# A change to a kernel

A Trainium2 kernel in Tile. Each change is traced through the code before it is run; then its result is given, and at the end why.

## The inputs

From the reference program:

~~~python
kernel_name = 'mk_decoder_postln_d1_seqx_r2_0d2d95'
~~~

The reference program's inputs, by name, type and shape:

~~~text
x: float32 [8, 512, 512]
ctx_1024: float32 [8, 512, 512]
mask_BxS2_bf1: bool [8, 512]
L0_attn_ln_w: float32 [512]
L0_attn_ln_b: float32 [512]
L0_attn_in_proj_w: float32 [512, 2048]
L0_attn_conv_w: float32 [1024, 4]
L0_attn_conv_b: float32 [1024]
L0_attn_x_proj_w: float32 [1024, 64]
L0_attn_dt_proj_w: float32 [32, 1024]
L0_attn_dt_proj_b: float32 [1024]
L0_attn_A_log: float32 [1024, 16]
L0_attn_D_param: float32 [1024]
L0_attn_out_proj_w: float32 [1024, 512]
L0_attn_res_scale: float32 [1]
L0_xattn_Wq: float32 [512, 512]
L0_xattn_bq: float32 [512]
L0_xattn_Wk: float32 [512, 512]
L0_xattn_bk: float32 [512]
L0_xattn_Wv: float32 [512, 512]
L0_xattn_bv: float32 [512]
L0_xattn_Wo: float32 [512, 512]
L0_xattn_bo: float32 [512]
L0_ffn_wg: float32 [32, 512]
L0_ffn_w1: float32 [32, 512, 512]
L0_ffn_w2: float32 [32, 512, 512]
L0_ffn_w3: float32 [32, 512, 512]
L0_ffn_sw1: float32 [512, 512]
L0_ffn_sw2: float32 [512, 512]
L0_ffn_sw3: float32 [512, 512]
~~~

## The kernel

This version passes the check below. Parts that the changes do not touch are left out, as marked.

~~~python
from contextlib import ExitStack
from itertools import chain
import concourse.bass as bass
import concourse.tile as tile
from concourse import mybir
from concourse.masks import make_identity
F32 = mybir.dt.float32
I32 = mybir.dt.int32
U8 = mybir.dt.uint8
AF = mybir.ActivationFunctionType
ALU = mybir.AluOpType
AX = mybir.AxisListType
PSUM = bass.MemoryType.PSUM
DRAM = bass.MemoryType.DRAM
P = 128
B, S, D = 8, 512, 512
DC = D // P
EPS = 1e-5
LN_EXP = "natural_log_exp_and_others"
DI = 1024
NST = 16
RANK = 32
CC = DI // P
T = 256
NT_ = T // P
NG = NST // 4
NQ = 4
QP = P // NQ
NB = 4
NPB = 3
HS = S // 2
NH = 16
HD = 32
SC = S // P
E = 32
K = 4
G = 8
EG = E // G
LG = 4
N = B * S
CAP = int(1.25 * N * K / E)
SLOTS = E * CAP
CJ = CAP // P
HALF = CAP // 2
COLS = (256, 224, HALF, 288)
ROW = D + E + 1
def layernorm(nc, pool, tiles, outs, name, wait=lambda part: part, then=None):
    n = len(tiles)
    mv = pool.tile([P, n, 2], F32, tag=f"{name}mv")
    for j, t in enumerate(tiles):
        st = pool.tile([P, 6], F32, tag=f"{name}st")
        nc.vector.bn_stats(st, t)
        nc.vector.bn_aggr(mv[:, j, :], st)
    v = pool.tile([P, n], F32, tag=f"{name}v")
    nc.vector.tensor_scalar(v, mv[:, :, 1], EPS, None, ALU.add)
    def roots():
        r = pool.tile([P, n], F32, tag=f"{name}r")
        nc.scalar.activation(r, v, AF.Ln)
        nc.scalar.activation(r, r, AF.Exp, scale=-0.5)
        def scaled():
            m = pool.tile([P, n], F32, tag=f"{name}m")
            nc.vector.tensor_tensor(m, v, r, ALU.mult)
            nc.vector.tensor_tensor(m, m, r, ALU.mult)
            nc.vector.tensor_scalar(m, m, -0.5, 1.5, ALU.mult, ALU.add)
            nc.vector.tensor_tensor(r, r, m, ALU.mult)
            less = pool.tile([P, n], F32, tag=f"{name}less")
            nc.vector.scalar_tensor_tensor(less, mv[:, :, 0], -1.0, r, ALU.mult, ALU.mult)
            for j, (t, o) in enumerate(zip(tiles, outs)):
                nc.scalar.activation(o, t, AF.Identity, bias=less[:, j : j + 1], scale=r[:, j : j + 1])
            if then:
                then()
        return wait(scaled)
    return wait(roots)
def layers(ctx, tc, a, x1d, filld, based, xbuf, arm):
    nc = tc.nc
    mp = ctx.enter_context(tc.tile_pool(name="l_mamba", bufs=1))
    bcp = ctx.enter_context(tc.tile_pool(name="l_bc", bufs=2 * NST // NG))
    cp = ctx.enter_context(tc.tile_pool(name="l_const", bufs=1))
    sm = ctx.enter_context(tc.tile_pool(name="l_small", bufs=2))
    gm = ctx.enter_context(tc.tile_pool(name="l_gate", bufs=1))
    p1 = ctx.enter_context(tc.tile_pool(name="l_p1", bufs=1))
    p2 = ctx.enter_context(tc.tile_pool(name="l_p2", bufs=2))
    p3 = ctx.enter_context(tc.tile_pool(name="l_p3", bufs=2))
    dp = ctx.enter_context(tc.tile_pool(name="l_dram", bufs=2, space=DRAM))
    psm = ctx.enter_context(tc.tile_pool(name="l_psm", bufs=2, space=PSUM))
    psy = ctx.enter_context(tc.tile_pool(name="l_psy", bufs=1, space=PSUM))
    pss = ctx.enter_context(tc.tile_pool(name="l_pss", bufs=2, space=PSUM))
    pso = ctx.enter_context(tc.tile_pool(name="l_pso", bufs=1, space=PSUM))
    ident = cp.tile([P, P], F32, name="l_ident")
    make_identity(nc, ident)
    def const(name, shape, src):
        t = cp.tile(shape, F32, name=f"l_{name}")
        nc.sync.dma_start(t, src)
        return t
    def rows(w):
        return w.rearrange("(c p) f -> p c f", p=P)
    def pieces():
# ... lines 98 to 107 left out
        for n, src in enumerate(order + [None]):
            nxt = None
            if src is not None:
                nxt = mp.tile([P, 4 * 2 * P], F32, tag="wm", name="wm", bufs=3).rearrange(
# ... lines 112 to 117 left out
    def begun(it):
        first = next(it)
        return chain([first], it)
    x0 = mp.tile([P, NT_, D], F32, tag="xt", name="xt")
# ... lines 122 to 128 left out
    w_dt = cp.tile([2 * RANK, DI], F32, name="l_w_dt")
# ... lines 130 to 135 left out
    bq = cp.tile([P, DC], F32, name="l_bq")
    bk = cp.tile([P, DC], F32, name="l_bk")
    bv = cp.tile([P, DC], F32, name="l_bv")
    wg = cp.tile([P, DC, E], F32, name="l_wg")
    aneg = cp.tile([P, CC, NQ, NG], F32, name="l_aneg")
    conv_tail = cp.tile([P, CC, 3], F32, name="l_conv_tail")
    state = cp.tile([P, CC // 2, NG, 2, NB], F32, name="l_state")
    nothing = cp.tile([P, NB, 1], F32, name="l_nothing")
    nc.gpsimd.memset(nothing, 0.0)
    das = [mp.tile([P, NB, T + 1], F32, name=f"l_da{i}") for i in range(2)]
    for da in das:
        nc.gpsimd.memset(da[:, :, 0:1], 0.0)
    ones = cp.tile([P, P], F32, name="l_ones")
    nc.gpsimd.memset(ones, 1.0)
    fold = cp.tile([P, QP], F32, name="l_fold")
# ... lines 151 to 155 left out
    before = cp.tile([P, P], F32, name="l_before")
# ... lines 157 to 159 left out
    lower = cp.tile([P, G, G], F32, name="l_lower")
# ... lines 161 to 169 left out
    masked = cp.tile([P, SC, E + K], F32, name="l_masked")
    nc.gpsimd.memset(masked[:, :, E:], -2.0)
    tops = cp.tile([P, SC, 8], F32, name="l_tops")
    first = cp.tile([P, E], F32, name="l_first")
    nc.gpsimd.iota(first, pattern=[[CAP, E]], base=-SLOTS, channel_multiplier=0, allow_small_or_imprecise_dtypes=True)
    first = first.unsqueeze(1).to_broadcast([P, SC, E])
    taken = cp.tile([P, SC + 1, E], F32, name="l_taken")
    nc.gpsimd.memset(taken, 0.0)
    qas, kas = [], []
    for i in range(NPB):
        qas.append(cp.tile([P, S], F32, name=f"l_qa{i}"))
        kas.append(cp.tile([P, S + HS], F32, name=f"l_ka{i}"))
# ... lines 182 to 184 left out
    va = cp.tile([P, SC, NH // 2, 3 * HD], F32, name="l_va")
    nc.gpsimd.memset(va[:, :, :, HD : 2 * HD], 1.0)
    def big(tag, name):
        return p1.tile([P, SC * (ROW if tag == "s1" else D)], F32, tag=tag, name=name)
    def quad(tag, name):
        return big(tag, name)[:, 0 : DC * S].rearrange("p (c t) -> p c t", c=DC)
# ... lines 191 to 193 left out
    def clear(e):
        nc.sync.dma_start(
            xbuf[e * CAP : (e + 1) * CAP, :].rearrange("(j p) d -> p j d", p=P),
            zero.unsqueeze(1).to_broadcast([P, CJ, ROW]),
        )
# ... lines 199 to 213 left out
    left, clock = [], []
    def wait(part):
        return (clock[0] + 3 if clock else 0), part
    def behind(part):
        return (clock[0] + 3 - (clock[0] + 2) % 3 if clock else 0), part
    def settle(force=False):
        due, later = [], []
        for x in left:
            (due if force or not clock or x[0] <= clock[0] else later).append(x)
        for _, part in due:
            rest = part()
            if rest:
                later.append(rest if isinstance(rest, tuple) else (0, rest))
        left[:] = later
        return due
    def dry(force=True):
        while settle(force):
            pass
    def load_x(b, t, f):
        f["xt"] = xt = mp.tile([P, NT_, D], F32, tag="xt", name="xt")
        nc.sync.dma_start(xt, a["x"][b, t * T : (t + 1) * T, :].rearrange("(j p) d -> p j d", p=P))
    def norm_x(f):
        xt = f["xt"]
        xs = [xt[:, j, :] for j in range(NT_)]
        return layernorm(nc, sm, xs, xs, "ln1", wait)
    def flip_x(q, f):
        if q == 0:
            f["xnT"], f["xs"] = mp.tile([P, DC, T], F32, tag="xnT", name="xnT"), {}
        xn, xnT = f["xt"], f["xnT"]
        ps = psm.tile([P, 2, T], F32, tag="mm", name="ps_t")
# ... lines 244 to 247 left out
        def scaled():
            for i in range(2):
                dc = 2 * q + i
                nc.scalar.activation(
                    xnT[:, dc, :], ps[:, i, :], AF.Identity, bias=lnb[:, dc : dc + 1], scale=lnw[:, dc : dc + 1]
                )
        return scaled
    def project(f, name):
        w = next(piece)
        ps = psm.tile([P, 2, T], F32, tag="mm", name=name)
# ... lines 258 to 267 left out
    def convolve(t, q, f):
        c0 = 2 * q
        ps = project(f, "ps_x")
        def first_tap():
            xp = mp.tile([P, 2, T + 3], F32, tag="xp", name="xp")
# ... lines 273 to 279 left out
            f["xs"][q] = xs = mp.tile([P, 2, T], F32, tag="xs", name="xs", bufs=5)
# ... lines 281 to 285 left out
            def other_taps():
                for i in range(2):
                    acc = xs[:, i, :]
                    for k in range(1, 4):
                        nc.vector.scalar_tensor_tensor(
                            acc, xp[:, i, k : k + T], cw[:, c0 + i, k : k + 1], acc, ALU.mult, ALU.add
                        )
            return wait(other_taps)
        return first_tap
    def gate_x(q, f):
        if q == 0:
            f["zs"] = mp.tile([P, CC, T], F32, tag="zs", name="zs")
        ps = project(f, "ps_z")
        return lambda: nc.scalar.copy(f["zs"][:, 2 * q : 2 * q + 2, :], ps) and None
    def silu(*tiles):
        for v in tiles:
            tc.keep_in_program_order(nc.scalar.activation(v, v, AF.Silu))
        tc.keep_in_program_order(nc.scalar.preload_act_table_set(LN_EXP))
    def x_proj(f):
        psd = psm.tile([P, 2, T], F32, tag="mm", name="ps_d")
        for c in range(CC):
            nc.tensor.matmul(
                psd[0:64, 0, :], w_x[:, c, :], f["xs"][c // 2][:, c % 2, :], start=(c == 0), stop=(c == CC - 1)
            )
        def spill():
            f["xd"] = xd = mp.tile([64, T], F32, tag="xd", name="xd")
            nc.scalar.copy(xd, psd[0:64, 0, :])
            f["scr"] = scr = dp.tile([2 * NST, T], F32, tag="scr", name="scr")
            nc.sync.dma_start(scr, xd[RANK : RANK + 2 * NST, :])
        return spill
    def bcast(f, g):
        got = []
        for r0 in (g, NST + g):
            t = bcp.tile([P, T], F32, tag="bc", name="bc")
            src = f["scr"].rearrange("(n s g) t -> n g s t", n=2, s=NQ)[r0 // NST, r0 % NST]
            nc.sync.dma_start(t, src.unsqueeze(0).to_broadcast([QP, NQ, T]))
            got.append(t.unsqueeze(1).to_broadcast([P, NB, T]))
        f["bc", g] = got
    def repeat(f, q, what, jj):
        f["rep", what, q, jj] = to = mp.tile([P, 2, 2, T], F32, tag="rep", name="rep", bufs=5)
        for j in range(2):
            r0 = (2 * jj + j) * QP
            src = f["ready", q][what][r0 : r0 + QP].rearrange("c i t -> c (i t)")
            nc.sync.dma_start(
                to[:, j].rearrange("p i t -> p (i t)"), src.unsqueeze(1).to_broadcast([QP, NQ, 2 * T])
            )
    def prepare(q, f):
        ps = psm.tile([P, 2, T], F32, tag="mm", name="ps_dt")
# ... lines 334 to 338 left out
        def exponentials():
            u = mp.tile([P, 2, T], F32, tag="u", name="u")
            dt = mp.tile([P, 2, T], F32, tag="dt", name="dt")
# ... lines 342 to 346 left out
            l = mp.tile([P, 2, T + 3], F32, tag="xp", name="l")[:, :, 0:T]
            nc.scalar.activation(l, u, AF.Ln, bias=1.0)
            w = dtx = mp.tile([P, 2, T], F32, tag="dtx", name="dtx")
            nc.scalar.activation(w, u, AF.Identity, bias=1.0)
            def both():
                nc.vector.scalar_tensor_tensor(w, w, -1.0, u, ALU.add, ALU.subtract)
                nc.vector.tensor_tensor(l, l, w, ALU.subtract)
                nc.vector.tensor_tensor(dt, dt, l, ALU.add)
                nc.vector.tensor_tensor(dtx, dt, f["xs"][q], ALU.mult)
                f["ready", q] = dt, dtx
                return wait(timesD)
            def timesD():
                for i in range(2):
                    c = 2 * q + i
                    nc.scalar.activation(
                        f["xs"][q][:, i, :], f["xs"][q][:, i, :], AF.Identity, scale=dpar[:, c : c + 1]
                    )
            return wait(both)
        return exponentials
    def decays(f, q, g, jj, da):
        dt = f["rep", 0, q, jj]
        for n in range(NB):
            j, i = n // 2, n % 2
            nc.scalar.activation(
                da[:, n, 1:], dt[:, j, i, :], AF.Exp, scale=aneg[:, 2 * q + i, 2 * jj + j, g : g + 1]
            )
    def carry(t, q, g, jj):
        last = state[:, q, g, jj].unsqueeze(2)
        h = mp.tile([P, NB, T + 1], F32, tag="h", name="h", bufs=6)
        nc.scalar.copy(h[:, :, 0:1], last if t else nothing)
        return h
    def steps_in(f, q, g, jj, h):
        dtx = f.pop(("rep", 1, q, jj)) if g == NG - 1 else f["rep", 1, q, jj]
        nc.vector.tensor_tensor(
            h[:, :, 1:], dtx.rearrange("p j i t -> p (j i) t"), f["bc", g][0], ALU.mult
        )
    def scan(da, h):
        flat = h.rearrange("p n t -> p (n t)")
        nc.vector.tensor_tensor_scan(flat, da.rearrange("p n t -> p (n t)"), flat, 0.0, ALU.mult, ALU.add)
    def keep(t, q, g, jj, h):
        if t < S // T - 1:
            nc.scalar.copy(state[:, q, g, jj].unsqueeze(2), h[:, :, T : T + 1])
    def collect(f, q, g, jj, h):
# ... lines 390 to 394 left out
        def products():
            if g == 0:
                f["py"] = psy.tile([P, 2, T], F32, tag="py", name="py")
                nc.tensor.matmul(f["py"], ident, xs, start=True, stop=False)
            for j in range(NQ):
                nc.tensor.matmul(
                    f["py"][j * QP : (j + 1) * QP, :, :],
                    fold,
                    hs[j // 2][:, 2 * (j % 2) : 2 * (j % 2) + 2, 0:T],
                    start=False,
                    stop=g == NG - 1,
                )
        return products
    def gated(q, f):
        f["xs"].pop(q)
        pair = f["zs"][:, 2 * q : 2 * q + 2, :]
        nc.vector.tensor_tensor(pair, pair, f["py"], ALU.mult)
    def twice_x(b, t, f):
        f["o"] = o = mp.tile([P, NT_, D], F32, tag="xt", name="o")
        nc.sync.dma_start(o, a["x"][b, t * T : (t + 1) * T, :].rearrange("(j p) d -> p j d", p=P))
        nc.scalar.mul(o, o, 2.0)
    def back(half, b, t, f):
        if half == 0:
            f["po"] = [psm.tile([P, D], F32, tag="mm", name="po") for j in range(NT_)]
# ... lines 419 to 429 left out
        def norm():
            outs = [o[:, j, :] for j in range(NT_)]
            for j in range(NT_):
                nc.vector.scalar_tensor_tensor(outs[j], pos[j], rs, outs[j], ALU.mult, ALU.add)
            r0 = b * S + t * T
            to = x1d[r0 : r0 + T, :].rearrange("(j p) d -> p j d", p=P)
            return layernorm(nc, sm, outs, outs, "ln2", wait, lambda: nc.sync.dma_start(to, o))
        return wait(norm)
    loaded = {}
    def load(name):
        loaded[name] = w = p2.tile([P, DC, D], F32, tag="wa", name="wa")
        nc.sync.dma_start(w, rows(a[name]))
    def new(shape, name):
        return gm.tile([P, SC, *shape], F32, tag=name, name=name)
    def wide(t, shape):
        return t.to_broadcast([P, SC, *shape])
    def pick(b, x2t, x2T, st):
        pl = psm.tile([P, SC, E], F32, tag="mm", name="ps_l")
        for j in range(SC):
            for dc in range(DC):
                nc.tensor.matmul(
                    pl[:, j, :], x2T[:, dc, j * P : (j + 1) * P], wg[:, dc, :], start=(dc == 0), stop=(dc == DC - 1)
                )
        return wait(lambda: choose(b, x2t, pl, st))
    def choose(b, x2t, pl, st):
        m1 = new([1], "g_m1")
# ... lines 456 to 468 left out
        both = p3.tile([P, D], F32, tag="row", name="g_eq").rearrange("p (n j g h) -> p n j g h", n=2, j=SC, g=G)
# ... lines 470 to 480 left out
        nc.vector.tensor_tensor(w4, w4, kept, ALU.add)
        return wait(lambda: best(b, x2t, sc, st)) if b < B - 1 else best(b, x2t, sc, st)
    def best(b, x2t, sc, st):
        for j in range(SC):
# ... lines 485 to 492 left out
        def weights():
            nc.vector.tensor_scalar(ws, ws, 1e-9, None, ALU.add)
            nc.vector.reciprocal(ws, ws)
            nc.vector.memset(masked[:, :, E:], -2.0)
            nc.vector.tensor_tensor(sc, sc, any_, ALU.mult)
            nc.vector.tensor_tensor(x2t[:, :, D : D + E], sc, wide(ws, [E]), ALU.mult)
            nc.gpsimd.iota(
                x2t.bitcast(I32)[:, :, D + E :], pattern=[[P, SC], [0, 1]], base=b * S, channel_multiplier=1
            )
            return wait(lambda: place(any_, st))
        if b < B - 1:
            return wait(weights)
        st["place"] = weights()[1]
    def place(any_, st):
        flat = any_.rearrange("p j e -> p (j e)")
        pbn = psm.tile([P, 2, SC * E], F32, tag="mm", name="ps_b")
        pb, pn = pbn[:, 0, :], pbn[:, 1, :]
        nc.tensor.matmul(pb, before, flat, start=True, stop=True)
        nc.tensor.matmul(pn, ones, flat, start=True, stop=True)
        return wait(lambda: locate(any_, pb, pn, st))
    def locate(any_, pb, pn, st):
        for j in range(SC):
# ... lines 515 to 527 left out
        st["dest"] = dest = gm.tile([P, SC, K], I32, tag="g_dest", name="dest")
        nc.vector.tensor_scalar(dest, tops[:, :, 0:K], -1.0, None, ALU.add)
        if not clock:
            many, more, at = (taken[:, j, :] for j in (SC, 1, 2))
            nc.vector.tensor_scalar(more, many, float(2 * COLS[1]), -1.0, ALU.is_gt, ALU.mult)
            nc.vector.tensor_scalar(at, many, float(2 * COLS[0]), 3.0, ALU.is_gt, ALU.mult)
            nc.vector.tensor_tensor(more, more, at, ALU.add)
            nc.vector.scalar_tensor_tensor(arm, many, float(2 * COLS[3]), more, ALU.is_le, ALU.add)
        if clock:
            for j in range(SC):
                send(j, st)
    def send(j, st):
        for k in range(K):
            put = nc.gpsimd.indirect_dma_start(
                out=xbuf,
                out_offset=bass.IndirectOffsetOnAxis(ap=st["dest"][:, j, k : k + 1], axis=0),
                in_=st["x2t"][:, j, :],
                in_offset=None,
                bounds_check=SLOTS - 1,
                oob_is_err=False,
            )
            tc.declare_no_dep(put.ins, group="slots", reason="other slots")
            tc.add_to_no_dep_group("slots", put.ins)
    kept = {}
    def sources(b):
        st, todo = {}, []
        def begin():
            load("Wv")
            st["cT"] = cT = quad("s2", "cT")
            nc.sync.dma_start(cT, rows(a["ctx"][b]))
            st["mk"] = mk = p1.tile([P, S], U8, tag="mk", name="mk")
            nc.sync.dma_start(mk, a["mask"][b : b + 1, :].to_broadcast([P, S]))
            kept[b] = [dp.tile([S, D], F32, tag="vd", name="vd"), dp.tile([D, S + HS], F32, tag="kd", name="kd")]
        def values(pc):
            if pc == 0:
                load("Wk")
            w, cT = loaded["Wv"], st["cT"]
            ps = dense(lambda dc: cT[:, dc, pc * P : (pc + 1) * P], lambda dc: w[:, dc, :])
            def put():
                v = p3.tile([P, D], F32, tag="row", name="v")
                nc.scalar.copy(v, ps)
                nc.sync.dma_start(kept[b][0][pc * P : (pc + 1) * P, :], v)
            return put
        def keys(oc):
            if oc == 0 and b:
                load("Wq")
            w, cT = loaded["Wk"], st["cT"]
            ps = dense(lambda dc: w[:, dc, oc * P : (oc + 1) * P], lambda dc: cT[:, dc, :])
            def put():
                k = p3.tile([P, D], F32, tag="row", name="k")
                nc.vector.scalar_tensor_tensor(k, ps, bk[:, oc : oc + 1], st["mk"], ALU.add, ALU.mult)
                nc.sync.dma_start(kept[b][1][oc * P : (oc + 1) * P, 0:S], k)
                less = p3.tile([P, D], F32, tag="row", name="less")[:, 0:HS]
                nc.vector.tensor_tensor(less, k[:, 0:HS], k[:, HS:], ALU.subtract)
                nc.sync.dma_start(kept[b][1][oc * P : (oc + 1) * P, S:], less)
            return put
        todo.append((0, begin, False))
        for j in range(SC):
            todo.append((3.4, lambda j=j: values(j), False))
        for j in range(DC):
            todo.append((3.4, lambda j=j: keys(j), False))
        return todo
    def dense(lhs, rhs, row=None):
        ps = psm.tile([P, S], F32, tag="mm", name="ps_p")
        for dc in range(DC):
            nc.tensor.matmul(ps, lhs(dc), rhs(dc), start=(dc == 0), stop=(dc == DC - 1 and row is None))
        if row is not None:
            nc.tensor.matmul(ps, ones[RANK : 2 * RANK, :], row, start=False, stop=True)
        return ps
    def units(b):
        st = {}
        todo = []
        def begin():
            if b == B - 1:
                load("Wq")
            st["x1T"] = quad("s1", "x1T")
            vd, st["kd"] = kept.pop(b)
            for pc in range(SC):
                for j in range(2):
                    nc.sync.dma_start(
                        va[:, pc, :, 2 * j * HD : (2 * j + 1) * HD],
                        vd[pc * P : (pc + 1) * P, :].rearrange("p (i j d) -> p i j d", j=2, d=HD)[:, :, j, :],
                    )
        def fetch(j):
            st["xr", j] = xr = p2.tile([P, D], F32, tag="xr", name="xr")
            nc.sync.dma_start(xr, x1d[b * S + j * P : b * S + (j + 1) * P, :])
        def flip(j):
            xr = st.pop(("xr", j))
            if j + 2 < SC:
                fetch(j + 2)
            ps = psm.tile([P, DC, P], F32, tag="mm", name="ps_tr")
            for dc in range(DC):
                nc.tensor.transpose(ps[:, dc, :], xr[:, dc * P : (dc + 1) * P], ident)
            return lambda: nc.scalar.copy(st["x1T"][:, :, j * P : (j + 1) * P], ps) and None
        def queries(oc):
            if oc == 0:
                load("Wo")
                st["qT"] = quad("s3", "qT")
            w, x1T = loaded["Wq"], st["x1T"]
            ps = dense(lambda dc: w[:, dc, oc * P : (oc + 1) * P], lambda dc: x1T[:, dc, :])
            return lambda: nc.scalar.activation(
                st["qT"][:, oc, :], ps, AF.Identity, bias=bq[:, oc : oc + 1], scale=HD**-0.5
            ) and None
        def spread(i):
            n = (b * NH // 2 + i) % NPB
            st[i] = qa, ka = qas[n], kas[n]
            for j in range(2):
                r0, r1 = (i % 2) * 2 * HD + j * HD, j * 2 * HD
                nc.sync.dma_start(qa[r1 : r1 + HD, :], st["qT"][r0 : r0 + HD, i // 2, :])
                h0 = (2 * i + j) * HD
                nc.sync.dma_start(ka[r1 : r1 + HD, :], st["kd"][h0 : h0 + HD, :])
                nc.sync.dma_start(ka[r1 + HD : r1 + HD + 1, :], filld[b : b + 1, :])
                nc.sync.dma_start(qa[r1 + HD + 1 : r1 + HD + 2, :], ka[r1 + HD + 2 : r1 + HD + 3, 0:S])
        def maximum(i, lt):
            qa, ka = st[i]
            if lt == 0:
                st["mx", i] = p2.tile([P, SC, 2], F32, tag="mx", name="mx")
            ps = pss.tile([P, 2, S], F32, tag="sc", name="ps_s")
            for j in range(2):
                r = slice(j * 2 * HD, (j + 1) * 2 * HD)
                nc.tensor.matmul(ps[:, j, :], qa[r, lt * P : (lt + 1) * P], ka[r, HS:], start=True, stop=True)
            mx = st["mx", i]
            def ramp():
                up = p2.tile([P, 2, S], F32, tag="eT", name="up")[:, :, 0:HS]
                nc.scalar.activation(up, ps[:, :, HS:], AF.Relu)
                def largest():
                    for j in range(2):
                        nc.vector.tensor_tensor_reduce(
                            up[:, j, :], ps[:, j, 0:HS], up[:, j, :], 1.0, -3e38, ALU.add, ALU.max, mx[:, lt, j : j + 1]
                        )
                return 0, largest
            return ramp
        def negate(i):
            mx = st.pop(("mx", i))
            pm = psm.tile([P, S], F32, tag="mm", name="ps_m")
            for lt in range(SC):
                nc.tensor.transpose(pm[0:2, lt * P : (lt + 1) * P], mx[:, lt, :], ident)
            def put():
                nm = p3.tile([P, D], F32, tag="row", name="nm")
                nc.scalar.mul(nm[0:2, :], pm[0:2, :], -1.0)
                for j in range(2):
                    r0 = j * 2 * HD + HD + 1
                    nc.sync.dma_start(st[i][0][r0 : r0 + 1, :], nm[j : j + 1, :])
            return put
        def weigh(i, kc):
            qa, ka = st[i]
            ps = pss.tile([P, 2, S], F32, tag="sc", name="ps_t")
            for j in range(2):
                r = slice(j * 2 * HD, (j + 1) * 2 * HD)
                nc.tensor.matmul(ps[:, j, :], ka[r, kc * P : (kc + 1) * P], qa[r, :], start=True, stop=True)
            def exponentials():
                st["eT", i, kc] = eT = p2.tile([P, 2, S], F32, tag="eT", name="eT")
                nc.scalar.activation(eT, ps, AF.Exp)
            return exponentials
        def gather(i, kc):
            if kc == 0:
                st["po"] = pso.tile([P, S], F32, tag="po", name="po")
                if i == 0:
                    st["attT"] = quad("s2", "attT")
            po, eT = st["po"], st.pop(("eT", i, kc))
            for j in range(2):
                nc.tensor.matmul(
# ... lines 690 to 697 left out
            def split():
                raw = p3.tile([P, D], F32, tag="row", name="raw")
                nc.scalar.copy(raw, po)
                if i % 2 == 0:
                    st["total"] = p1.tile([P, S], F32, tag="total", name="total")
                attT, total, oc = st["attT"], st["total"], i // 2
                for j in range(2):
                    r0, r1 = (0, HD) if j == 0 else (3 * HD, 2 * HD)
                    to = slice((i % 2) * 2 * HD + j * HD, (i % 2) * 2 * HD + (j + 1) * HD)
                    nc.sync.dma_start(attT[to, oc, :], raw[r0 : r0 + HD, :])
                    nc.sync.dma_start(total[to, :], raw[r1 : r1 + HD, :])
            return split
        def divide(oc):
            attT, total = st["attT"], st["total"]
            late = wait if oc < DC - 1 else lambda part: part
            def inverse():
                r = p3.tile([P, D], F32, tag="row", name="r")
                nc.scalar.activation(r, total, AF.Ln)
                nc.scalar.activation(r, r, AF.Exp, scale=-1.0)
                def newton():
                    nc.vector.tensor_tensor(total, total, r, ALU.mult)
                    nc.vector.scalar_tensor_tensor(total, total, -2.0, r, ALU.add, ALU.mult)
                    nc.vector.scalar_tensor_tensor(
                        attT[:, oc, :], attT[:, oc, :], -1.0, total, ALU.mult, ALU.mult
                    )
                return late(newton)
            return late(inverse)
        def output(lt):
            if lt == 0:
                st["x2t"] = big("s1", "x2t").rearrange("p (j r) -> p j r", j=SC)
                st["x2"] = [st["x2t"][:, j, 0:D] for j in range(SC)]
            xr = st.pop(("xr", lt))
            if lt + 1 < SC:
                fetch(lt + 1)
            w, attT = loaded["Wo"], st["attT"]
            pp = dense(lambda dc: attT[:, dc, lt * P : (lt + 1) * P], lambda dc: w[:, dc, :], bo)
            def add_up():
                nc.vector.tensor_tensor(st["x2"][lt], pp, xr, ALU.add)
                if lt == SC - 1:
                    return layernorm(nc, sm, st["x2"], st["x2"], "ln3")
            return add_up
        def flip2(j):
            if j == 0:
                load("sw3")
                st["x2T"] = quad("s3", "x2T")
            ps = psm.tile([P, DC, P], F32, tag="mm", name="ps_tr")
            for dc in range(DC):
                nc.tensor.transpose(ps[:, dc, :], st["x2"][j][:, dc * P : (dc + 1) * P], ident)
            return lambda: nc.scalar.copy(st["x2T"][:, :, j * P : (j + 1) * P], ps) and None
        def hidden(name, ic):
            x2T = st["x2T"]
# ... lines 749 to 752 left out
            w, hT = loaded[name], st["hT"]
            ps = dense(lambda dc: w[:, dc, ic * P : (ic + 1) * P], lambda dc: x2T[:, dc, :])
            def use():
                if name == "sw3":
                    if "silu" in st:
                        return st["silu"][0], use
                    nc.vector.tensor_tensor(hT[:, ic, :], hT[:, ic, :], ps, ALU.mult)
                    return
                nc.scalar.copy(hT[:, ic, :], ps)
                if ic == DC - 1:
                    st["silu"] = behind(lambda: st.pop("silu") and silu(hT))
                    return st["silu"]
            return use
        def shared(j):
            w, hT = loaded["sw2"], st["hT"]
            pz = dense(lambda dc: hT[:, dc, j * P : (j + 1) * P], lambda dc: w[:, dc, :])
            def out():
                z = p3.tile([P, D], F32, tag="row", name="z")
                nc.vector.tensor_tensor(z, pz, st["x2"][j], ALU.add)
                r0 = b * S + j * P
                nc.sync.dma_start(based[r0 : r0 + P, :], z)
            return out
        def add(weight, fn, *args, dry=False):
            todo.append((weight, lambda: fn(*args), dry))
        more = sources(b + 1) if b + 1 < B else []
        todo += more[:-SC]
# ... lines 779 to 781 left out
        for j in range(SC):
            todo += more[j - SC : len(more) + j - SC + 1]
            add(0.5, flip, j)
        for j in range(DC):
# ... lines 786 to 790 left out
        def max_at(m):
            if late:
                add(0.4, negate, late.pop(), dry=True)
            if m < pairs * SC:
                add(0.9, maximum, m // SC, m % SC)
                if m % SC == SC - 1:
                    late.append(m // SC)
        for m in range(ahead):
            max_at(m)
# ... lines 800 to 814 left out
        for j in range(SC):
            add(0.5, flip2, j, dry=(j == 0))
        end = b == B - 1
        if end:
            add(1.5, lambda: pick(b, st["x2t"], st["x2T"], st), dry=True)
        sends = [(0, send, j, st) for j in range(SC)]
        for ic in range(DC):
            add(3.4, hidden, "sw1", ic, dry=(ic == 0))
            if ic == 0 and not end:
                add(1.5, lambda: pick(b, st["x2t"], st["x2T"], st))
        for ic in range(DC):
            add(3.4, hidden, "sw3", ic)
            if end and ic == 0:
                add(0.5, lambda: st["place"]())
            if ic == 1 and end:
                for part in sends:
                    add(*part)
# ... lines 832 to 834 left out
    def biases():
        nc.vector.tensor_scalar(bq, bq, HD**-0.5, None, ALU.mult)
        mu8 = p3.tile([P, D], F32, tag="row", name="mu8").bitcast(U8)[0:B, 0:S]
        nc.sync.dma_start(mu8, a["mask"])
        fl = p3.tile([P, D], F32, tag="row", name="fl")
# ... lines 840 to 842 left out
        less = p3.tile([P, D], F32, tag="row", name="less")[0:B, 0:HS]
        nc.vector.tensor_tensor(less, fl[0:B, 0:HS], fl[0:B, HS:], ALU.subtract)
        nc.sync.dma_start(filld[:, S:], less)
        rep = p3.tile([P, D], F32, tag="row", name="rep")
        psb = psm.tile([P, D], F32, tag="mm", name="ps_bo")
# ... lines 848 to 852 left out
        row = p3.tile([P, D], F32, tag="row", name="bo")[0:1, :]
# ... lines 854 to 858 left out
    def do(fn, *args, first=False):
        if first:
            dry(False)
        rest = fn(*args)
        settle()
        if rest:
            left.append(rest if isinstance(rest, tuple) else (0, rest))
    def finish_silu(*tiles):
        if not clock:
            dry()
        silu(*tiles)
    def work(k):
        front = 6.9 if k in (2, 3) else 3.4 if 4 <= k < 8 or k in (12, 14, 17, 20, 23) else 1.0 if k in (11, 25) else 0.0
        return 1.2 + front
# ... lines 873 to 900 left out
        after = chunks[i + 1] if i + 1 < len(chunks) else None
# ... lines 902 to 913 left out
            def part(fn, *args, first=False):
                parts.append((do, fn, *args, first))
# ... lines 916 to 946 left out
            def run(m):
                clock[0] += 1
                settle()
                for x in thirds[m]:
                    if x[0] is do:
                        do(*x[1:-1], first=x[-1])
                    else:
                        x[0](*x[1:])
# ... lines 955 to 1009 left out
def experts(ctx, tc, a, xbuf, based, arm):
    nc = tc.nc
    cp = ctx.enter_context(tc.tile_pool(name="e_const", bufs=1))
    wp = ctx.enter_context(tc.tile_pool(name="e_w", bufs=2))
    p2 = ctx.enter_context(tc.tile_pool(name="e_p2", bufs=2))
    psx = ctx.enter_context(tc.tile_pool(name="e_psx", bufs=3, space=PSUM))
    psy = ctx.enter_context(tc.tile_pool(name="e_psy", bufs=2, space=PSUM))
    pst = ctx.enter_context(tc.tile_pool(name="e_pst", bufs=2, space=PSUM))
    pso = ctx.enter_context(tc.tile_pool(name="e_pso", bufs=1, space=PSUM))
    ident = cp.tile([P, P], F32, name="e_ident")
    make_identity(nc, ident)
    FH = D // 2
    def load(e):
        got = {}
        got["x"] = xe = p2.tile([P, CJ, ROW], F32, tag="xe", name="xe", bufs=3)
        start = nc.sync.dma_start if e else nc.scalar.dma_start
        nc.sync.dma_start(xe, xbuf[e * CAP : (e + 1) * CAP, :].rearrange("(j p) d -> p j d", p=P))
        for n in ("w1", "w3", "w2"):
            got[n] = w = wp.tile([P, DC, D], F32, tag=n, name=n)
            start(w, a[n][e].rearrange("(c p) f -> p c f", p=P))
        return got
    def A(w, i, j):
        return w[:, 2 * j : 2 * j + 2, i * FH : (i + 1) * FH]
    def BW(w, j, k):
        return w[:, 2 * j : 2 * j + 2, k * FH : (k + 1) * FH]
    def B(x, j, k):
        return x[:, 2 * j : 2 * j + 2, k * HALF : (k + 1) * HALF]
    def room_w(got, n):
        s1, s2, s4 = (wp.tile([P, 2, FH], F32, tag=f"{n}s{i}", name="s", bufs=1 if n == "hT" else 2) for i in (1, 2, 4))
        got[n, "s"] = s1, s2, A(got[n], 1, 0), s4
    def sums_w(got, n):
        w = got[n]
        s1, s2, _, s4 = got[n, "s"]
        for o, x, y, op in (
            (s1, A(w, 1, 0), A(w, 1, 1), ALU.add),
            (s2, s1, A(w, 0, 0), ALU.subtract),
            (A(w, 1, 0), A(w, 0, 0), A(w, 1, 0), ALU.subtract),
            (s4, A(w, 0, 1), s2, ALU.subtract),
        ):
            nc.vector.tensor_tensor(o, x, y, op)
            yield
    def sums_w13(got):
        for n in ("w1", "w3"):
            for i, _ in enumerate(sums_w(got, n)):
                if i % 2:
                    yield
    def flip(got, j, copy=nc.vector.tensor_copy):
        ps = pst.tile([P, D], F32, tag="tr", name="ps_t")
        for dc in range(DC):
            nc.tensor.transpose(ps[:, dc * P : (dc + 1) * P], got["x"][:, j, dc * P : (dc + 1) * P], ident)
        to = got["xT"].rearrange("p c (k t) -> p c k t", k=2)[:, :, :, j * P // 2 : (j + 1) * P // 2]
        copy(to, ps.rearrange("p (c t k) -> p c k t", c=DC, k=2))
    def sums_x(got):
        x = got["xT"]
        t1, t2, t4 = (p2.tile([P, 2, HALF], F32, tag=f"t{i}", name="t") for i in (1, 2, 4))
        got["t"] = t1, t2, B(x, 0, 1), t4
        nc.vector.tensor_tensor(t1, B(x, 0, 1), B(x, 0, 0), ALU.subtract)
        nc.vector.tensor_tensor(t2, B(x, 1, 1), t1, ALU.subtract)
        nc.vector.tensor_tensor(B(x, 0, 1), B(x, 1, 1), B(x, 0, 1), ALU.subtract)
        nc.vector.tensor_tensor(t4, B(x, 1, 0), t2, ALU.subtract)
    def room_w2(got):
        got["t2"] = [wp.tile([P, 2, FH], F32, tag=f"w2t{i}", name="t", bufs=1) for i in range(4)]
    def sums_w2(got):
        w = got["w2"]
        t1, t2, t3, t4 = got["t2"]
        for o, x, y in (
            (t1, BW(w, 0, 1), BW(w, 0, 0)),
            (t2, BW(w, 1, 1), t1),
            (t3, BW(w, 1, 1), BW(w, 0, 1)),
            (t4, BW(w, 1, 0), t2),
        ):
            nc.vector.tensor_tensor(o, x, y, ALU.subtract)
            yield
    def product(ps, w, r, x, more=False):
        cols = ps.shape[-1]
        for n in range(2):
            nc.tensor.matmul(
                ps, w[:, n, r * P : (r + 1) * P], x[:, n, 0:cols], start=not more and n == 0, stop=n == 1,
                skip_group_check=more,
            )
    def hidden(got, r, side, cols):
# ... lines 1091 to 1094 left out
        def keep(ps, m, tag):
            v = p2.tile([P, HALF], F32, tag=f"{tag}{m}", name=tag)[:, 0:cols]
            nc.scalar.copy(v, ps)
            return v
        def use(m, i, k, ps, more=None):
            to = hT.rearrange("p c (t k) -> p c t k", k=2)[:, 2 * i + r, 0:cols, k]
            if more is not None:
                v = more if m else to
                nc.vector.tensor_tensor(v, ps, more, ALU.add)
            else:
                v = ps
            if m:
                nc.vector.tensor_tensor(to, to, v, ALU.mult)
            else:
                nc.scalar.activation(to, v, AF.Silu)
        p1, pu, p5 = [], [], []
        xs = [None, None]
        for m, (w, s1, s2, s3, s4) in enumerate(ws):
            xs[m] = psx.tile([P, HALF], F32, tag="h", name="ps_h")[:, 0:cols]
            product(xs[m], A(w, 0, 0), r, B(x, 0, 0))
            p1.append(keep(xs[m], m, "p1"))
        for m, (w, s1, s2, s3, s4) in enumerate(ws):
            ps = psy.tile([P, HALF], F32, tag="h2", name="ps_h")[:, 0:cols]
            product(ps, A(w, 0, 1), r, B(x, 1, 0))
            use(m, 0, 0, ps, p1[m])
        next(side, None)
        for m, (w, s1, s2, s3, s4) in enumerate(ws):
            product(xs[m], s2, r, t2, more=True)
            pu.append(keep(xs[m], m, "pu"))
        next(side, None)
        ys = []
        for m, (w, s1, s2, s3, s4) in enumerate(ws):
            ys.append(psy.tile([P, HALF], F32, tag="h2", name="ps_h")[:, 0:cols])
            product(ys[m], s1, r, t1)
            p5.append(keep(ys[m], m, "p5"))
        next(side, None)
        for m, (w, s1, s2, s3, s4) in enumerate(ws):
            product(xs[m], s3, r, t3, more=True)
            use(m, 1, 1, xs[m], p5[m])
        for m, (w, s1, s2, s3, s4) in enumerate(ws):
            product(ys[m], s4, r, B(x, 1, 1), more=True)
            use(m, 0, 1, ys[m], pu[m])
        next(side, None)
        for m, (w, s1, s2, s3, s4) in enumerate(ws):
            product(xs[m], A(w, 1, 1), r, t4, more=True)
            use(m, 1, 0, xs[m])
    def fifth(e, got, cols):
        j, y = CJ - 1, got["y"][CJ - 1]
        if 2 * cols <= j * P:
            nc.vector.memset(y, 0.0)
            return
        po = pso.tile([P, D], F32, tag="po", name="po")
        for ic in range(DC):
            nc.tensor.matmul(
                po, got["hT"][:, ic, j * P : (j + 1) * P], got["w2"][:, ic, :], start=(ic == 0), stop=(ic == DC - 1)
            )
        nc.scalar.activation(y, po, AF.Identity, scale=got["x"][:, j, D + e : D + e + 1])
    def give(e, got, side, first):
        xe, hT, w2 = got["x"], got["hT"], got["w2"]
# ... lines 1154 to 1156 left out
        def weight(j):
            return xe[:, j, D + e : D + e + 1]
        def keep(ps, r, tag, j):
            v = p2.tile([P, HALF], F32, tag=f"{tag}{r}", name=tag)[:, 0:FH]
            nc.scalar.activation(v, ps, AF.Identity, scale=weight(j))
            return v
        def use(j, k, ps, more):
            nc.vector.scalar_tensor_tensor(ys[j][:, k * FH : (k + 1) * FH], ps, weight(j), more, ALU.mult, ALU.add)
        def put(j):
            put = nc.gpsimd.indirect_dma_start(
                out=based,
                out_offset=bass.IndirectOffsetOnAxis(ap=xe.bitcast(I32)[:, j, D + E :], axis=0),
                in_=ys[j],
                in_offset=None,
                bounds_check=N - 1,
                oob_is_err=False,
                compute_op=ALU.add,
            )
            tc.declare_no_dep(put.ins, group=f"rows{e}", reason="an expert's slots hold distinct tokens")
            tc.add_to_no_dep_group(f"rows{e}", put.ins)
        s1, s2, s3, s4 = got["hT", "s"]
        next(side, None)
        xs, p1, pu, p5 = [], [], [], []
        for r in both:
            xs.append(psx.tile([P, HALF], F32, tag="h", name="ps_o")[:, 0:FH])
            product(xs[r], A(hT, 0, 0), r, BW(w2, 0, 0))
            p1.append(keep(xs[r], r, "p1", r))
        put(CJ - 1)
        next(side, None)
        for r in both:
            ps = psy.tile([P, HALF], F32, tag="h2", name="ps_o")[:, 0:FH]
# ... lines 1188 to 1193 left out
        for r in both:
            product(xs[r], s2, r, t2, more=True)
            with ExitStack() as late:
                if mybir.EngineType.Activation in first:
                    late.enter_context(tc.issue_after(first[mybir.EngineType.Activation]))
                pu.append(keep(xs[r], r, "pu", r))
        next(side, None)
        zs = []
        for r in both:
            zs.append(psy.tile([P, HALF], F32, tag="h2", name="ps_o")[:, 0:FH])
            product(zs[r], s1, r, t1)
            p5.append(keep(zs[r], r, "p5", 2 + r))
        for r in both:
            product(xs[r], s3, r, t3, more=True)
# ... lines 1208 to 1214 left out
        for r in both:
            product(xs[r], A(hT, 1, 1), r, t4, more=True)
            nc.scalar.activation(ys[2 + r][:, 0:FH], xs[r], AF.Identity, scale=weight(2 + r))
            put(2 + r)
    def between(nxt):
        for j in range(2, CJ):
            flip(nxt, j)
            if j == CJ - 1:
                sums_x(nxt)
            yield
    nxt = load(0)
    nxt["xT"] = p2.tile([P, DC, CAP], F32, tag="xT", name="xT")
# ... lines 1227 to 1247 left out
    def chosen(which, sizes, body):
        if len(sizes) == 1:
            body(sizes[0])
            return
        with tc.If(which < len(sizes) - 1) as few:
            chosen(which, sizes[:-1], body)
        with few.Else():
            body(sizes[-1])
    first = {}
    def choice(e):
        ins, (val,) = nc.values_load_multi_w_load_instructions(arm[0:1, e : e + 1])
        first.update((i.ins.engine, i.ins) for i in ins)
        return val
    which = choice(0)
    for e in range(E):
        got, nxt = nxt, load(e + 1) if e + 1 < E else None
        got["hT"] = p2.tile([P, DC, CAP], F32, tag="hT", name="hT", bufs=1)
        room_w2(got)
        room_w(got, "hT")
        got["y"] = [p2.tile([P, D], F32, tag="y", name="y", bufs=CJ + 2) for j in range(CJ)]
        if nxt:
            nxt["xT"] = p2.tile([P, DC, CAP], F32, tag="xT", name="xT")
            room_w(nxt, "w1")
            room_w(nxt, "w3")
        chosen(which, COLS, lambda cols: first_half(e, got, nxt, cols))
        if nxt:
            which = choice(e + 1)
        give(e, got, between(nxt) if nxt else iter(()), first if nxt else {})
def finish(ctx, tc, based, out):
    nc = tc.nc
    sm = ctx.enter_context(tc.tile_pool(name="c_small", bufs=4))
    pp = ctx.enter_context(tc.tile_pool(name="c_p", bufs=4))
    tc.keep_in_program_order(nc.scalar.preload_act_table_set(LN_EXP))
    last = None
    def sums(i):
        rows = slice(i * S, (i + 1) * S)
        acc = pp.tile([P, SC, D], F32, tag="acc", name="acc")
        nc.sync.dma_start(acc, based[rows, :].rearrange("(p j) d -> p j d", j=SC))
        mv = sm.tile([P, SC, 2], F32, tag="mv", name="mv")
        for j in range(SC):
            st = sm.tile([P, 6], F32, tag="st", name="st")
            nc.vector.bn_stats(st, acc[:, j, :])
            nc.vector.bn_aggr(mv[:, j, :], st)
        v = sm.tile([P, SC], F32, tag="v", name="v")
        nc.vector.tensor_scalar(v, mv[:, :, 1], EPS, None, ALU.add)
        r = sm.tile([P, SC], F32, tag="r", name="r")
        nc.scalar.activation(r, v, AF.Ln)
        nc.scalar.activation(r, r, AF.Exp, scale=-0.5)
        return rows, acc, mv, v, r
    def end(rows, acc, mv, v, r):
        m = sm.tile([P, SC], F32, tag="m", name="m")
        nc.vector.tensor_tensor(m, v, r, ALU.mult)
        nc.vector.tensor_tensor(m, m, r, ALU.mult)
        nc.vector.tensor_scalar(m, m, -0.5, 1.5, ALU.mult, ALU.add)
        nc.vector.tensor_tensor(r, r, m, ALU.mult)
        nc.vector.scalar_tensor_tensor(m, mv[:, :, 0], -1.0, r, ALU.mult, ALU.mult)
        o = pp.tile([P, SC, D], F32, tag="o", name="o")
        for j in range(SC):
            nc.scalar.activation(o[:, j, :], acc[:, j, :], AF.Identity, bias=m[:, j : j + 1], scale=r[:, j : j + 1])
        nc.scalar.dma_start(out[rows, :].rearrange("(p j) d -> p j d", j=SC), o)
    for i in range(B):
        now = sums(i)
        if last:
            end(*last)
        last = now
    end(*last)
def program(tc, a, out):
    nc = tc.nc
    with tc.tile_pool(name="dram", bufs=1, space=DRAM) as dram, tc.tile_pool(name="one", bufs=1) as one:
        x1d = dram.tile([N, D], F32, name="x1d")
        filld = dram.tile([B, S + HS], F32, name="filld")
        based = dram.tile([N, D], F32, name="based")
        xbuf = dram.tile([SLOTS, ROW], F32, name="xbuf")
        arm = one.tile([P, E], I32, name="arm")
        nc.scalar.preload_act_table_set(LN_EXP)
        with ExitStack() as ctx:
            layers(ctx, tc, a, x1d, filld, based, xbuf, arm)
        with ExitStack() as ctx:
            experts(ctx, tc, a, xbuf, based, arm)
        with ExitStack() as ctx:
            finish(ctx, tc, based, out)
def kernel(**inputs):
    import numpy as np
# ... lines 1331 to 1333 left out
    def cols(v):
        return v.reshape(-1, P).T
    layouts = {
        "ctx": lambda v: v.transpose(0, 2, 1),
        "mask": lambda v: v.view(np.uint8),
        "ln_w": cols, "ln_b": cols, "conv_b": cols, "dt_proj_b": cols, "D_param": cols, "bq": cols, "bk": cols,
        "Wq": lambda v: v.T, "Wk": lambda v: v.T, "Wv": lambda v: v.T, "Wo": lambda v: v.T, "wg": lambda v: v.T,
    }
    nc = bacc.Bacc("TRN2", target_bir_lowering=False, num_devices=1)
    arrays, args = {}, {}
    for name, v in inputs.items():
        short = names.get(name) or name.split("_", 2)[2]
        v = np.ascontiguousarray(layouts.get(short, lambda v: v)(np.asarray(v)))
        arrays[f"in_{short}"] = v
        args[short] = nc.dram_tensor(f"in_{short}", v.shape, mybir.dt.from_np(v.dtype), kind="ExternalInput").ap()
    out = nc.dram_tensor("out", (N, D), F32, kind="ExternalOutput").ap()
# ... lines 1350 to 1354 left out
~~~

## The check

Each version is built for the chip and then run in the instruction-level simulator with its race detector on. The run must end, and the outputs must be finite and agree with the reference within bounds. A version can fail by a data race, a semaphore race, a deadlock, NaN or inf, wrong values, a read of memory that it has not written, or a refusal by the build. The simulator fills memory that was never written with NaN and refuses most reads of bytes that still belong to an earlier tile. Tile gives a tile its slot at its first write; tiles of one tag take their slots in the order in which the code first writes them, while other ready work may be reordered; a deadlock over slots is found when the kernel is built. The race detector takes semaphore waits and drains, with what follows from them, as order. Queue order serves between TensorE's matmuls and transposes, except in the row-tile case below; on another engine it does not order a compute instruction's write after an earlier compute instruction's read, whatever the distance. It also counts as data races, when nothing orders them, two engines on one PSUM bank and 32-partition quadrant, reads included; two matmuls from different row tiles of one tiling mode into one bank and quadrant; and two Pool instructions in which different Q7 cores both read or both write the same 16 partitions, the cores being counted from each operand's start partition. A wait on an engine's compute instruction covers its earlier compute instructions. Most reads of SBUF or PSUM bytes last written under another tensor's name are refused, padding included.

## Change 1, to the kernel above

~~~diff
--- before.py
+++ after.py
@@ -655,7 +655,7 @@
                         nc.vector.tensor_tensor_reduce(
                             up[:, j, :], ps[:, j, 0:HS], up[:, j, :], 1.0, -3e38, ALU.add, ALU.max, mx[:, lt, j : j + 1]
                         )
-                return 0, largest
+                return (clock[0] + 1 if clock else 0), largest
             return ramp
         def negate(i):
             mx = st.pop(("mx", i))
@@ -1278,35 +1278,41 @@
     sm = ctx.enter_context(tc.tile_pool(name="c_small", bufs=4))
     pp = ctx.enter_context(tc.tile_pool(name="c_p", bufs=4))
     tc.keep_in_program_order(nc.scalar.preload_act_table_set(LN_EXP))
-    last = None
-    def sums(i):
-        rows = slice(i * S, (i + 1) * S)
-        acc = pp.tile([P, SC, D], F32, tag="acc", name="acc")
-        nc.sync.dma_start(acc, based[rows, :].rearrange("(p j) d -> p j d", j=SC))
-        mv = sm.tile([P, SC, 2], F32, tag="mv", name="mv")
-        for j in range(SC):
+    accs = []
+    for i in range(B):
+        acc = pp.tile([P, SC, D], F32, tag="acc", name="acc", bufs=B)
+        nc.sync.dma_start(acc, based[i * S : (i + 1) * S, :].rearrange("(p j) d -> p j d", j=SC))
+        accs.append(acc)
+    groups = [(0,), (1, 2), (3, 4), (5, 6), (7,)]
+    def sums(group):
+        n = SC * len(group)
+        mv = sm.tile([P, n, 2], F32, tag="mv", name="mv")
+        for k in range(n):
             st = sm.tile([P, 6], F32, tag="st", name="st")
-            nc.vector.bn_stats(st, acc[:, j, :])
-            nc.vector.bn_aggr(mv[:, j, :], st)
-        v = sm.tile([P, SC], F32, tag="v", name="v")
+            nc.vector.bn_stats(st, accs[group[k // SC]][:, k % SC, :])
+            nc.vector.bn_aggr(mv[:, k, :], st)
+        v = sm.tile([P, n], F32, tag="v", name="v")
         nc.vector.tensor_scalar(v, mv[:, :, 1], EPS, None, ALU.add)
-        r = sm.tile([P, SC], F32, tag="r", name="r")
+        r = sm.tile([P, n], F32, tag="r", name="r")
         nc.scalar.activation(r, v, AF.Ln)
         nc.scalar.activation(r, r, AF.Exp, scale=-0.5)
-        return rows, acc, mv, v, r
-    def end(rows, acc, mv, v, r):
-        m = sm.tile([P, SC], F32, tag="m", name="m")
+        return group, mv, v, r
+    def end(group, mv, v, r):
+        n = SC * len(group)
+        m = sm.tile([P, n], F32, tag="m", name="m")
         nc.vector.tensor_tensor(m, v, r, ALU.mult)
         nc.vector.tensor_tensor(m, m, r, ALU.mult)
         nc.vector.tensor_scalar(m, m, -0.5, 1.5, ALU.mult, ALU.add)
         nc.vector.tensor_tensor(r, r, m, ALU.mult)
         nc.vector.scalar_tensor_tensor(m, mv[:, :, 0], -1.0, r, ALU.mult, ALU.mult)
-        o = pp.tile([P, SC, D], F32, tag="o", name="o")
-        for j in range(SC):
-            nc.scalar.activation(o[:, j, :], acc[:, j, :], AF.Identity, bias=m[:, j : j + 1], scale=r[:, j : j + 1])
-        nc.scalar.dma_start(out[rows, :].rearrange("(p j) d -> p j d", j=SC), o)
-    for i in range(B):
-        now = sums(i)
+        for i, c in enumerate(group):
+            for j in range(SC):
+                t, k = accs[c][:, j, :], i * SC + j
+                nc.scalar.activation(t, t, AF.Identity, bias=m[:, k : k + 1], scale=r[:, k : k + 1])
+            nc.scalar.dma_start(out[c * S : (c + 1) * S, :].rearrange("(p j) d -> p j d", j=SC), accs[c])
+    last = None
+    for group in groups:
+        now = sums(group)
         if last:
             end(*last)
         last = now
~~~

### Trace

1. The diff, hunk by hunk.
 - `largest` inside `maximum`: its due time changes from 0 to `clock[0] + 1` while `clock` is non-empty. It touches `mx` (pool `l_p2`, tag "mx", `[P, 4, 2]`), `up` (tag "eT", 2 slots) and `ps` (PSUM tag "sc", 2 slots).
 - `finish`, loads: eight `acc` tiles with `bufs=B`, all loaded up front.
 - `finish`, `sums`: works on a group of one or two batches. `mv`, `v` and `r` have n = 4 or 8 columns.
 - `finish`, `end`: normalizes in place in `accs[c]` and stores from there. Tag "o" is gone.

2. Space in `finish`. Each `acc` is 4 × 512 × 4 = 8192 bytes per partition. Before: 4 × 8192 for "acc" plus 4 × 8192 for "o", 65536 bytes. After: 8 × 8192 = 65536 bytes. The `sm` tiles grow by at most 32 bytes each (`mv` 64), which is negligible. This closes.

3. Indices in `finish`. Group (0,): n = 4, k = 0..3, `group[k // 4]` = 0. Group (1, 2): n = 8, so k = 0..3 read batch 1 and k = 4..7 read batch 2. In `end`, `k = i * SC + j` gives 0..3 for the first member and 4..7 for the second, the same columns that `mv` was written in. Group (7,): n = 4. All eight batches are covered once. Load and store use the same `(p j) d` arrangement, so rows return to their places.

4. Could the in-place write race with the statistics or with the store? `nc.scalar.activation(t, t, ...)` writes `accs[c]` after `bn_stats` read it. `m` depends on `mv`, which depends on every `bn_stats` of the group, and Tile orders accesses to one tile with semaphores. The store reads the tile that the activations wrote, so it waits for them. No later tile takes an "acc" slot: eight tiles, eight slots. The elementwise read and write share one address. This closes.

5. Could the loads overtake the accumulating DMAs into `based`? `based` is one Tile DRAM tile, and the new reads name the same rows as before. Its writers are traced in `experts`, earlier than `finish`, so the read-after-write dependency is recorded. The "rows" groups drop dependencies only between an expert's own `put` calls. This closes.

6. Small tiles with `sums` one group ahead of `end`: two generations of `mv`, `v` and `r` are live, against 4 slots. `m` is used only in `end`. No slot cycle arises.

7. Now `largest`. Who needs its result? `negate(i)` transposes `mx[:, lt, :]` for lt = 0..3 on TensorE. Tile derives the dependency from the order in which code is traced, so `largest` for lt = 3 must be called before `negate`. What enforces that? `add(0.4, negate, late.pop(), dry=True)`. The queueing lines are partly unseen; `do` is printed: `if first: dry(False)`, then `fn`, then `settle()`, then the returned rest is appended to `left`.

8. `dry(False)` repeats `settle(False)`, which runs only entries with `x[0] <= clock[0]`. Old case: `ramp` is appended as `(0, ramp)`. The first pass runs it and gets `(0, largest)`. The second pass runs `largest`, so `mx[:, 3, :]` is written before `negate` runs. New case at clock c: the first pass runs `ramp` and gets `(c + 1, largest)`. The second pass finds c + 1 > c and leaves it. `dry(False)` ends and `negate` runs with that column unwritten.

9. Does a tick always fall between them? `max_at` appends pair 0 to `late` at m = 3, after adding `maximum(0, 3)`. `max_at(4)` begins with `negate(0)`. In `for m in range(ahead): max_at(m)` nothing separates them. `ahead` is not printed. However, `weigh(0, 0)` uses the row of `qa` that `negate(0)` sends, so the fifth call should precede it. That points to `ahead` of at least 5, or to an equivalent call next in the unseen part.

10. Run the adjacent items by hand. Same third, clock c: `do(maximum)` calls `settle()` before appending `(0, ramp)`. Then `do(negate, first=True)` behaves as in step 8: lt = 3 is missing. Boundary between them: `run` raises the clock to c + 1 and its `settle()` runs `ramp`, which returns `(c + 2, largest)`. `dry(False)` at c + 1 leaves it again. One tick alone is therefore not enough. It needs another `do` after `maximum` in its own third, or a further tick. The weights 0.9 and 0.4 are small beside the 3.4 of a dense product, so close placement is likely, although the lines that fill `thirds` are left out.

11. A middle pair: there `weigh` and `gather` may stand between, so `ramp` can run in the earlier third and `largest` at the next tick. Such pairs may be safe. With `clock` empty the old 0 applies, so work outside the clocked steps is safe too. Neither helps the first pair of a batch that is processed under the clock.

12. Consequence. For the first pair, `mx` has columns lt = 0..2 at most written; column 3 has no write before the transpose. The slot is fresh, so the simulator holds NaN there as never-written memory; a later pair in a reused slot would meet bytes of the earlier `mx`. Since `largest` is traced afterwards, Tile orders it as a write after the read, which leaves no race but the wrong order. The two values per partition then go into `pm` and `nm`.

13. Could the extra tick deadlock on "sc" or "eT" instead? A third `ps` waits for the first one's `largest`, a VectorE instruction that does not depend on the third matmul. Other ready work may be reordered, so the printed lines show no cycle.

14. Weighing: the `finish` rewrite closes. The deferred `largest` loses the guarantee that `dry=True` gave `negate`, and the adjacent pair most likely reads an unwritten `mx` column. The forecast is a read of never-written memory, with NaN on the way as the nearest alternative. The unseen placement into thirds is what could still save it.

Verdict before the run: it reads memory that it has not written, or goes out of bounds (chance of passing: 24 in 100).

### Result

The version produced NaN or inf.

~~~text
NonfiniteError: ps_m_2774 has 512 nan elements, 50%
~~~

## Trying a fix

Steps 8 and 10 found this fault. `ps_m_2774` is `pm` in `negate`. Its four transposes fill 2 × 512 = 1024 elements, 256 each, so 512 NaN, or 50%, means two `mx` column pairs were unwritten, likely lt = 2 and 3, not lt = 3 alone. The repair must run every owed `largest` before the transposes.

~~~diff
--- before.py
+++ after.py
@@ -648,15 +648,21 @@
                 nc.tensor.matmul(ps[:, j, :], qa[r, lt * P : (lt + 1) * P], ka[r, HS:], start=True, stop=True)
             mx = st["mx", i]
+            owed = st.setdefault(("owed", i), {})
             def ramp():
                 up = p2.tile([P, 2, S], F32, tag="eT", name="up")[:, :, 0:HS]
                 nc.scalar.activation(up, ps[:, :, HS:], AF.Relu)
                 def largest():
+                    if owed.pop(lt, None) is None:
+                        return
                     for j in range(2):
                         nc.vector.tensor_tensor_reduce(
                             up[:, j, :], ps[:, j, 0:HS], up[:, j, :], 1.0, -3e38, ALU.add, ALU.max, mx[:, lt, j : j + 1]
                         )
+                owed[lt] = largest
                 return (clock[0] + 1 if clock else 0), largest
             return ramp
         def negate(i):
+            for part in list(st.pop(("owed", i)).values()):
+                part()
             mx = st.pop(("mx", i))
             pm = psm.tile([P, S], F32, tag="mm", name="ps_m")
~~~

The dry pass before `negate` still runs each pending `ramp`, which records its `largest`. `negate` then runs the recorded ones, so all four `mx` columns are written before the transposes, and entries remaining in `left` become empty calls. The one-tick delay stays wherever time allows. No tile is added. The remaining risks are the unseen placement of items and an error in `finish` that the NaN hid; its counts and space close, so a pass is likely. Chance of passing: 88 in 100.

The patched version passed the check.

The patched version passed, on the simulator only and not on a chip. The patch cures the fault: every owed `largest` is traced before its transposes, provided each `ramp` has run. It gives up the added tick only where `negate` comes before a `largest` falls due. That the missing columns were lt = 2 and 3, and that `dry=True` reaches `dry(False)`, rest on left-out lines. No other printed place needs mending, and `finish` had no run of its own.

## Why change 1 failed

Tile takes dependencies from the order in which the code is traced, so a `largest` traced after `negate` is ordered after that read and cannot supply it. The rule comes from the code's way of deferring parts together with Tile's ordering. Before the change, the due time 0 protected these lines: the dry pass before `negate` ran each `ramp` and then its `largest`.

The change was not run on a chip, but the fault would be there too: `negate` would take leftover SBUF bytes as row maxima, so `Exp` could overflow or vanish. NaN in unwritten memory is the simulator's way of showing it.

The trace in hindsight. The cause was reached. The forecast put the refusal of a never-written read first and NaN as the nearest alternative; the message shows NaN. Steps 7 and 8 decided it.

Step 2, "grow by at most 32 bytes each (`mv` 64)": `mv` goes from 32 to 64 bytes, a growth of 32. Step 5, "Its writers are traced in `experts`": `shared` in `layers` also writes `based`. Neither alters the finding.

Step 10, "lt = 3 is missing", is incomplete: two columns were missing, which step 12's "at most" allowed. In one third, the `settle()` inside `do` for `maximum(0, 3)`, which comes after its matmuls and before its own `ramp` is queued, runs the previous `ramp` if that is still queued, so that `largest` also stays queued.

Steps 9 and 10 guessed at `ahead` and the unseen filling of `thirds`; the result shows that `negate` can follow closely enough to overtake a `largest`. The patched version passed with the rewrite of `finish` in place, which agrees with steps 2 to 6 but does not test that rewrite alone.

To carry over. When a deferred part gets a later due time, check each consumer that drains the queue only up to the current clock: a part not yet due is skipped, and its write is traced after the read.
